# A change to a kernel

A Trainium2 kernel in raw Bass. Each change is traced through the code before it is run; then its result is given, and at the end why.

## The inputs

From the reference program:

~~~python
kernel_name = 'mk_xattn_ffn_d4_seqx_r8_612d60'
~~~

The reference program's inputs, by name, type and shape:

~~~text
x: float32 [8, 128, 128]
ctx_1024: float32 [8, 128, 128]
L0_xattn_wq_w: float32 [128, 128]
L0_xattn_wq_b: float32 [128]
L0_xattn_wk_w: float32 [128, 128]
L0_xattn_wk_b: float32 [128]
L0_xattn_wv_w: float32 [128, 128]
L0_xattn_wv_b: float32 [128]
L0_xattn_wo_w: float32 [128, 128]
L0_xattn_wo_b: float32 [128]
L0_ffn_Wg: float32 [128, 8]
L0_ffn_gamma: float32 [8, 128]
L0_ffn_beta: float32 [8, 128]
L0_ffn_W1: float32 [8, 128, 512]
L0_ffn_b1: float32 [8, 512]
L0_ffn_W2: float32 [8, 512, 128]
L0_ffn_b2: float32 [8, 128]
L1_xattn_Wk: float32 [128, 128]
L1_xattn_bk: float32 [128]
L1_xattn_Wv: float32 [128, 128]
L1_xattn_bv: float32 [128]
L1_xattn_Wq: float32 [16, 128, 128]
L1_xattn_bq: float32 [16, 128]
L1_xattn_Wo: float32 [2048, 128]
L1_xattn_bo: float32 [128]
L1_xattn_Wg: float32 [128, 512]
L1_xattn_bg: float32 [512]
L1_xattn_Wl: float32 [128, 512]
L1_xattn_bl: float32 [512]
L1_xattn_Wm: float32 [512, 128]
L1_xattn_bm: float32 [128]
L1_xattn_g1: float32 [128]
L1_xattn_b1: float32 [128]
L1_xattn_g2: float32 [128]
L1_xattn_b2: float32 [128]
L1_ffn_Wg: float32 [128, 16]
L1_ffn_bg: float32 [16]
L1_ffn_bias: float32 [16]
L1_ffn_W1: float32 [16, 128, 256]
L1_ffn_b1: float32 [16, 256]
L1_ffn_W2: float32 [16, 256, 128]
L1_ffn_b2: float32 [16, 128]
L2_xattn_Wq: float32 [128, 128]
L2_xattn_bq: float32 [128]
L2_xattn_Wk: float32 [128, 128]
L2_xattn_bk: float32 [128]
L2_xattn_Wv: float32 [128, 128]
L2_xattn_bv: float32 [128]
L2_xattn_Wo: float32 [128, 128]
L2_xattn_bo: float32 [128]
L2_ffn_router_w: float32 [8, 128]
L2_ffn_w_gate: float32 [8, 128, 512]
L2_ffn_w_up: float32 [8, 128, 512]
L2_ffn_w_down: float32 [8, 512, 128]
L3_xattn_w_sim: float32 [384]
L3_xattn_b_sim: float32 [1]
L3_xattn_W_qv: float32 [512, 128]
L3_xattn_b_qv: float32 [128]
L3_ffn_router_w: float32 [8, 128]
L3_ffn_router_b: float32 [8]
L3_ffn_w1: float32 [8, 128, 512]
L3_ffn_b1: float32 [8, 512]
L3_ffn_w2: float32 [8, 512, 128]
L3_ffn_b2: float32 [8, 128]
L3_ffn_gamma: float32 [128]
L3_ffn_beta: float32 [128]
~~~

## The kernel

This version passes the check below. Parts that the changes do not touch are left out, as marked.

~~~python
import concourse.bass as bass
from concourse import mybir
from contextlib import ExitStack
NB, P, D = 8, 128, 128
T = NB * P
H = 16
DH = D // H
E0, F0 = 8, 512
E1, F1 = 16, 256
E2, F2 = 8, 512
F3 = 512
FM = 512
# ... lines 13 to 17 left out
    at = 0
# ... lines 19 to 37 left out
def pipelined(eng, order, groups, iterations, close):
    for stage, n, back in stages(order, groups, True, False):
        stage(0, n)
    close()
    if iterations > 1:
        with eng.Fori(1, iterations) as it:
            for stage, n, back in stages(order, groups, True, True):
                stage(it - back, n)
            close()
    for stage, n, back in stages(order, groups, False, True):
        stage(iterations - 1, n)
    close()
class Steps:
    def __init__(self, eng, sem):
        self.eng, self.sem, self.n = eng, sem, 0
    def one(self):
        self.n += 1
        return 1
    def close(self):
        if self.n:
            self.eng.wait_ge(self.sem, self.n)
            self.eng.sem_inc(self.sem, -self.n)
            self.n = 0
def build(nc, x_in, ctx_in, ctxT_in, cols_in, rows_in, sq_in, w0_in, w1q_in, w1o_in, w1m_in, w1_in,
# ... lines 62 to 69 left out
    with ctx:
        def sb(name, shape, dt=F32):
            return ctx.enter_context(nc.sbuf_tensor(name, shape, dt))
        def sem(name):
            return ctx.enter_context(nc.semaphore(name))
        x = sb("x_tok", [P, NB, D])
        xn = sb("xn_tok", [P, NB, D])
        xnT = sb("xn_feat", [D, T])
        ctxT = sb("ctx_feat", [D, T])
        kT = sb("keys_feat", [D, T])
        qT = sb("queries_feat", [D, T])
        iv = sb("values_ctx", [P, NB, D])
        mv = sb("values_state", [P, NB, D])
        xm = iv
        ctx_tok = mv
        att = sb("att_tok", [P, NB, D])
# ... lines 86 to 104 left out
        qh = part(0, t=P)
        qmk = part(2, t=P)
# ... lines 107 to 121 left out
        in_hi = sb("input_hi", [D, 2, T], F32R)
# ... lines 123 to 126 left out
        wq1 = sb("wq1", [D, H, D])
        wo1 = sb("wo1", [D, H, D])
        headsT_hi, headsT_lo, headsT_hi32 = h_hi[:, 4:6, :], h_lo[:, 4:6, :], h_hi32[:, 4:6, :]
        wq_hi = (in_hi[:, 1, :], w_hi[:, 1, :])
        wq_lo = (in_lo[:, 1, :], w_lo[:, 1, :])
        wo_hi = (w2_hi[:, :, :].rearrange("p a t -> p (a t)"), h_hi[:, 6:8, :].rearrange("p a t -> p (a t)"))
        wo_lo = (w2_lo[:, :, :].rearrange("p a t -> p (a t)"), h_lo[:, 6:8, :].rearrange("p a t -> p (a t)"))
# ... lines 134 to 140 left out
        ones = sb("ones", [P, 1])
        neg_half = sb("neg_half", [P, NB])
        expert_no = sb("expert_number", [P, E1])
        stats = sb("stats", [P, NB, 6])
        mean_var = sb("mean_var", [P, NB, 2])
        var_eps = sb("var_eps", [P, NB])
        rstd = sb("rstd", [P, NB])
# ... lines 148 to 180 left out
        def col(name, i=0, n=1):
            at = COLS[name][0] + i
            return cols[:, bass.ds(at, n)] if not isinstance(at, int) else cols[:, at:at + n]
        def row(name):
            at, n = ROWS[name]
            return rows[:, at:at + n]
        def row_b(name):
            return row(name)[:, None, :].broadcast_to([P, NB, D])
        def w(name, i=0, n=None):
            at, size = SQS[name]
            return sq[:, at + i:at + i + (n or size)]
        banks = [ctx.enter_context(nc.psum_tensor(f"banks{i}", [P, 2, 512], F32)) for i in range(4)]
        bank = [banks[i // 2][:, i % 2, :] for i in range(8)]
        def b4(i):
            return bank[i][:, :].rearrange("p (a b) -> p a b", a=4)
# ... lines 196 to 214 left out
        var_ready = sem("var_ready")
        rstd_ready = sem("rstd_ready")
        norm_tok_ready = sem("norm_tok_ready")
        transposed = sem("transposed")
        feat_ready = sem("feat_ready")
        feat_ready_dve = sem("feat_ready_dve")
        projected = sem("projected")
        qkv_ready = sem("qkv_ready")
# ... lines 223 to 225 left out
        scores_done = sem("scores_done")
        neg_max_ready = sem("neg_max_ready")
        probs_ready = sem("probs_ready")
        probsT_done = sem("probsT_done")
        probsT_done_b = sem("probsT_done_b")
        inverse_wide_ready = sem("inverse_wide_ready")
        probsT_ready = sem("probsT_ready")
# ... lines 233 to 244 left out
        v_free = sem("v_free")
        v_ready = sem("v_ready")
# ... lines 247 to 261 stand in the diff
        wo_done = sem("wo_done")
        wo_free = sem("wo_free")
# ... lines 264 to 270 left out
        input_ready = sem("input_ready")
# ... lines 272 to 274 left out
        input_hi_ready = sem("input_hi_ready")
        w_in_ready = [sem("w_in_ready0"), sem("w_in_ready1")]
        w_in_free = [sem("w_in_free0"), sem("w_in_free1")]
        w_out_free = [sem("w_out_free0"), sem("w_out_free1")]
        y_done = sem("y_done")
# ... lines 280 to 288 stand in the diff
        y_copied = sem("y_copied")
        y_turned = sem("y_turned")
        y_read = sem("y_read")
# ... lines 292 to 428 left out
        def halves(eng, order, f, close, between={}, before_last=None, after_first=None):
# ... lines 430 to 534 left out
        def _(pool):
# ... lines 536 to 566 left out
            def inverse_roots(halves=(0, 1)):
                for half in halves:
                    four = slice(4 * half, 4 * half + 4)
                    pool.wait_ge(var_ready, 1)
                    pool.sem_inc(var_ready, -1)
                    pool.tensor_tensor(rstd[:, four], var_eps[:, four], neg_half[:, four], ALU.pow)\
                        .then_inc(rstd_ready, 1)
# ... lines 574 to 654 left out
            def mixed(f):
# ... lines 656 to 677 left out
                def scale(s, fc):
                    e, half, h = s // 2, s % 2, h_full[:, f.slot(s, fc), :]
                    pool.wait_ge(cw_wide_loaded[e % 2], f.wide_count(e))
                    pool.wait_ge(first_ready, f.first_count(s, fc))
                    pool.tensor_tensor(h, h, cw_wide[:, e % 2, half * 512:(half + 1) * 512], ALU.mult)\
                        .then_inc(scaled_ready, 1)
# ... lines 684 to 701 left out
            def mlp_rows():
                pool.wait_ge(rows_wanted, 1)
                pool.sem_inc(rows_wanted, -1)
                pool.tensor_tensor(mv[:, :, :], xm[:, :, :], row_b("bm1"), ALU.add).then_inc(rows_added, 1)
                pool.tensor_tensor(x[:, :, :], x[:, :, :], row_b("be2"), ALU.add).then_inc(rows_added, 1)
# ... lines 707 to 711 left out
            def low_heads(raw, hi, lo, k, count):
                pool.wait_ge(attn_rounded, count)
                pool.tensor_tensor(lo[k], head_group(raw, k), hi[k].bitcast(F32), ALU.subtract)\
                    .then_inc(attn_split, 1)
# ... lines 716 to 740 stand in the diff
                def mlp_weights(it, n):
                    part = slice(512 * (n // 2 % 2), 512 * (n // 2 % 2) + 512)
# ... lines 743 to 750 left out
                    else:
                        pool.wait_ge(st.sem, st.n)
                        pool.tensor_tensor(w_lo[:, 0, part], w_in[:, part], w_hi[:, 0, part], ALU.subtract)\
                            .then_inc(st.sem, st.one())
                    if n == 18:
# ... lines 756 to 767 stand in the diff
            inverse_roots()
            narrow_attention(False)
            split_weights(ffn0, 0)
# ... lines 771 to 779 stand in the diff
            inverse_roots((0, 0, 1, 1))
            split_weights(ffn1, 0)
            mixed(ffn1)
            inverse_roots()
# ... lines 784 to 792 left out
        def _(act):
            st = Steps(act, act_steps)
            def evacuate_transposed(dst, also=(), split=False, at=0):
                for half in range(2):
                    act.wait_ge(transposed, 1)
                    act.sem_inc(transposed, -1)
                    tokens = slice(half * 512, (half + 1) * 512)
                    act.activation(dst[:, tokens], bank[at + half][:, :], ACT.Copy).then_inc(st.sem, st.one())
                    if split:
# ... lines 802 to 804 left out
                        act.sem_inc(input_hi_ready, 1)
                act.wait_ge(st.sem, st.n)
                act.sem_inc(feat_ready, 1)
# ... lines 808 to 810 left out
            def enter_halves(f):
                def take(half):
                    act.wait_ge(transposed, 1)
                    act.sem_inc(transposed, -1)
                    tokens = slice(half * 512, (half + 1) * 512)
                    source = bank[f.entry_bank(half)][:, :]
                    act.activation(in_hi[:, 0, tokens], source, ACT.Copy).then_inc(st.sem, st.one())
                    act.activation(xnT[:, tokens], source, ACT.Copy).then_inc(st.sem, st.one())
                    act.wait_ge(st.sem, st.n)
                    act.sem_inc(input_hi_ready, 1)
                    act.sem_inc(feat_ready, 1)
                take(0)
                return take
            def narrow_attention(prune):
                def exps(it, n):
                    act.wait_ge(neg_max_ready, 1)
                    act.sem_inc(neg_max_ready, -1)
                    for i in range(8):
                        h = 8 * (n % 2) + i
                        act.activation(prob[:, n // 2 % 2, h, :], b8(n % 3)[:, i, :], ACT.Exp,
                                       bias=neg_max8[:, n % 4, i:i + 1],
# ... lines 832 to 835 left out
                    if not prune:
                        act.sem_inc(probs_ready, 1)
                def copy_first(it, n):
                    act.wait_ge(probsT_done, 1)
                    act.sem_inc(probsT_done, -1)
# ... lines 841 to 846 left out
                if prune:
                    pipelined(act, [(exps, range(UNITS), 1), (copy_first, range(UNITS), 3)], UNITS, 1, st.close)
                else:
                    pipelined(act, [(exps, range(UNITS), 1)], UNITS, 1, st.close)
            def round_heads():
                act.wait_ge(w1_attn_loaded, 32)
# ... lines 853 to 903 stand in the diff
                act.activation(gap_exp[:, :], gap[:, :], ACT.Exp).then_inc(gap_exp_ready, 1)
# ... lines 905 to 920 left out
            def mixed(f):
# ... lines 922 to 930 left out
                def high_part(s, fc):
                    j = f.slot(s, fc)
                    act.wait_ge(weighted_ready, f.weighted_count(s, fc))
                    if f.gated:
                        act.activation(h_hi[:, j, :], bank[f.up_bank(s, fc)][:, :], ACT.Copy).then_inc(hi_ready, 1)
# ... lines 936 to 993 left out
                for half in range(2):
                    act.wait_ge(outputs_done, f.outputs_count(f.steps - 2 + half))
                    act.activation(y_feat[:, 4 * half:4 * half + 4, :], b4(f.sums[half]), ACT.Copy)\
                        .then_inc(sums_ready, 1)
            act.wait_ge(cols_loaded, 16)
            evacuate_transposed(xnT)
            narrow_attention(False)
            evacuate_transposed(xnT)
# ... lines 1002 to 1016 stand in the diff
            evacuate_transposed(xnT)
            narrow_attention(True)
            mixed(ffn2)
            evacuate_transposed(xnT, also=[feat_ready_dve])
            for g in range(2):
                act.wait_ge(x3_neg, 1)
                act.sem_inc(x3_neg, -1)
                for i in range(4):
                    b = 4 * g + i
                    act.activation(prob[:, 0, b, :], b4(g)[:, i, :], ACT.Exp,
                                   bias=neg_max[:, g, i:i + 1], accum_out=z[:, 0, b:b + 1])\
# ... lines 1028 to 1038 left out
        def _(pe):
            def mm(o, l, rh, start=True, stop=True, **kw):
                return pe.matmul(o, l, rh, start=start, stop=stop, **kw)
            def transpose_half(half, src, at):
                pe.wait_ge(norm_tok_ready, 1)
                pe.sem_inc(norm_tok_ready, -1)
                for i in range(4):
                    t = pe.transpose(b4(at)[:, i, :], src[:, 4 * half + i, :], ident[:, :])
                t.then_inc(transposed, 1)
            def transpose_tiles(src):
                for half in range(2):
                    transpose_half(half, src, half)
            def project(weight, src, at, halves=(0, 1), done=projected):
# ... lines 1052 to 1059 stand in the diff
            def split_products(o, left, right, start, stop):
                mm(o, left(LOW), right(HIGH), start=start, stop=False)
                mm(o, left(HIGH), right(LOW), start=False, stop=False)
                return mm(o, left(HIGH), right(HIGH), start=False, stop=stop)
            def narrow_attention(prune):
                def scores(it, n):
# ... lines 1066 to 1077 left out
                    m.then_inc(scores_done, 1)
                def turn(it, n):
                    pe.wait_ge(probs_ready, 1)
                    pe.sem_inc(probs_ready, -1)
# ... lines 1082 to 1095 left out
                def values(it, n):
                    pe.wait_ge(probsT_ready, 2)
                    pe.sem_inc(probsT_ready, -2)
# ... lines 1099 to 1108 left out
                def turn_sums(it, n):
# ... lines 1110 to 1152 left out
            def wide_attention():
                def queries(it, n):
                    h, tokens = n % 16, slice(n // 16 * 512, n // 16 * 512 + 512)
# ... lines 1156 to 1249 stand in the diff
                m.then_inc(router_done, 1)
            def turn_weights(experts):
# ... lines 1252 to 1269 left out
            def ffn(f, b2=None, source=None, router=None):
                def hidden(i, n):
# ... lines 1272 to 1285 left out
                    tokens = slice(half * 512, (half + 1) * 512)
                    for fc in range(f.FC):
# ... lines 1288 to 1291 left out
                        elif f.gated and (begun or fc == 3):
                            pe.wait_ge(h_ready, f.FC + (fc == 3) if begun else 1)
                        at_bank = f.hidden_bank(n, fc)
                        m = split_products(bank[at_bank][:, :],
                                           lambda part: f.w1((w_lo, w_hi)[part], sub, fc),
# ... lines 1297 to 1304 stand in the diff
                                               True, True)
                        m.then_inc(h_done, 1)
                def output(i, n):
# ... lines 1308 to 1315 left out
                    for t in range(4):
                        tokens = slice(t * P, (t + 1) * P)
# ... lines 1318 to 1324 left out
                def routing():
                    if source is not None:
                        pe.wait_ge(feat_ready, 2)
                        pe.sem_inc(feat_ready, -2)
# ... lines 1329 to 1336 left out
            def mixed(f, b2, source, router):
                def hidden(s):
# ... lines 1339 to 1349 left out
                    tokens = slice(half * 512, (half + 1) * 512)
# ... lines 1351 to 1412 left out
                def output(s):
# ... lines 1414 to 1466 left out
            pe.wait_ge(feat_ready, 1)
            pe.sem_inc(feat_ready, -1)
            project(w("wq0"), xnT, 6)
            pe.wait_ge(qkv_ready, 1)
            pe.sem_inc(qkv_ready, -1)
# ... lines 1472 to 1474 left out
            pe.wait_ge(feat_ready, 1)
            pe.sem_inc(feat_ready, -1)
            transpose_tiles(att)
            pe.wait_ge(feat_ready, 1)
            pe.sem_inc(feat_ready, -1)
            ffn(ffn0, b2_0, None, w("r0"))
            pe.wait_ge(sq_rest_loaded, 16)
# ... lines 1482 to 1492 stand in the diff
            wide_attention()
            ffn(mlp1, None, iv)
            mixed(ffn1, b2_1, xn, w("r1"))
            project(w("wk2"), ctxT, 2)
            project_tok(w("wv2"), ctxT, 4)
            transpose_tiles(xn)
            pe.wait_ge(feat_ready, 1)
            pe.sem_inc(feat_ready, -1)
            project(w("wq2"), xnT, 6)
            pe.wait_ge(qkv_ready, 1)
            pe.sem_inc(qkv_ready, -1)
# ... lines 1504 to 1507 left out
            pe.wait_ge(feat_ready, 1)
            pe.sem_inc(feat_ready, -1)
# ... lines 1510 to 1557 left out
        def _(dve):
            st = Steps(dve, dve_steps)
            def norm_stats(half, src, eps):
                batches = range(4 * half, 4 * half + 4)
                four = slice(4 * half, 4 * half + 4)
                dve.wait_ge(st.sem, st.n)
                for b in batches:
                    dve.bn_stats(stats[:, b, :], src[:, b, :]).then_inc(st.sem, st.one())
                dve.wait_ge(st.sem, st.n)
                for b in batches:
                    dve.bn_aggr(mean_var[:, b, :], stats[:, b, :]).then_inc(st.sem, st.one())
                dve.wait_ge(st.sem, st.n)
                dve.tensor_scalar(var_eps[:, four], mean_var[:, four, 1], eps, None, ALU.add)\
                    .then_inc(st.sem, st.one())
                dve.wait_ge(st.sem, st.n)
                dve.sem_inc(var_ready, 1)
            def norm_apply(half, src, dst, give=None, gamma=None, shift=None, meanwhile=None):
                batches = range(4 * half, 4 * half + 4)
                if gamma:
                    for b in batches:
                        dve.scalar_tensor_tensor(src[:, b, :], src[:, b, :], mean_var[:, b, 0:1],
                                                 row(gamma), ALU.subtract, ALU.mult)\
                            .then_inc(st.sem, st.one())
                    dve.wait_ge(st.sem, st.n)
                if meanwhile:
                    meanwhile()
                dve.wait_ge(rstd_ready, 1)
                dve.sem_inc(rstd_ready, -1)
                for b in batches:
                    if gamma:
                        dve.scalar_tensor_tensor(dst[:, b, :], src[:, b, :], rstd[:, b:b + 1], shift(b),
                                                 ALU.mult, ALU.add).then_inc(st.sem, st.one())
                    else:
                        dve.tensor_scalar(dst[:, b, :], src[:, b, :], mean_var[:, b, 0:1], rstd[:, b:b + 1],
                                          ALU.subtract, ALU.mult).then_inc(st.sem, st.one())
                dve.wait_ge(st.sem, st.n)
                if give:
                    dve.sem_inc(give, 1)
# ... lines 1596 to 1622 left out
            def copy_values(dst, at, bias):
                for half in range(2):
                    dve.wait_ge(projected, 1)
                    dve.sem_inc(projected, -1)
                    dve.tensor_tensor(dst[:, 4 * half:4 * half + 4, :], b4(at + half),
                                      row(bias)[:, None, :].broadcast_to([P, 4, D]), ALU.add)\
                        .then_inc(st.sem, st.one())
            def narrow_attention(prune):
# ... lines 1631 to 1707 left out
                def keep_values(it, n):
# ... lines 1709 to 1712 left out
                    dve.tensor_tensor(v_kept[:, :, :, :].rearrange("p b h c -> p (b h) c"),
                                      v_wide[:, :, :, :].rearrange("p b h c -> p (b h) c"),
                                      bank[7][:, 0:2 * H][:, :, None].broadcast_to([P, 2 * H, 32]),
                                      ALU.mult).then_inc(st.sem, st.one())
# ... lines 1717 to 1732 left out
            def attention_output():
                dve.wait_ge(x_bias_ready, 1)
                dve.sem_inc(x_bias_ready, -1)
                for half in range(2):
# ... lines 1737 to 1739 left out
                    dve.tensor_tensor(part, part, b4(2 + half), ALU.add).then_inc(st.sem, st.one())
                    norm_stats(half, x, 1e-5)
            def mlp_norm(half, *args):
# ... lines 1743 to 1770 stand in the diff
                    dve.wait_ge(st.sem, st.n)
                    dve.tensor_tensor(m, m, own, ALU.max).then_inc(st.sem, st.one())
                    dve.wait_ge(st.sem, st.n)
# ... lines 1774 to 1786 stand in the diff
                        .then_inc(st.sem, st.one())
                    dve.wait_ge(st.sem, st.n)
# ... lines 1789 to 1828 stand in the diff
                lg = logits[:, :, 0:experts]
# ... lines 1830 to 1852 left out
                dve.tensor_scalar(w_a[:, :], gap_exp[:, :], 1.0, None, ALU.add).then_inc(st.sem, st.one())
# ... lines 1854 to 1856 left out
                dve.tensor_tensor(w_b[:, :], w_a[:, :], gap_exp[:, :], ALU.mult).then_inc(st.sem, st.one())
# ... lines 1858 to 1891 left out
            def split_input(half):
                tokens = slice(half * 512, (half + 1) * 512)
                dve.wait_ge(input_hi_ready, 1)
                dve.sem_inc(input_hi_ready, -1)
                dve.tensor_tensor(in_lo[:, 0, tokens], xnT[:, tokens], in_hi[:, 0, tokens],
                                  ALU.subtract).then_inc(input_ready, 1)
            def scaled_input(e, sub):
                for half in range(2):
                    tokens = slice(half * 512, (half + 1) * 512)
# ... lines 1901 to 1906 left out
            def ffn(f, finish, between={}, before_last=None):
# ... lines 1908 to 1922 left out
                def output(i, n):
# ... lines 1924 to 2009 left out
            def residual_into(dst):
                def finish(e, n, ps):
                    part = dst[:, 4 * n:4 * n + 4, :]
                    dve.tensor_tensor(part, part, ps, ALU.add).then_inc(st.sem, st.one())
# ... lines 2014 to 2027 left out
            dve.sem_inc(qkv_ready, 1)
# ... lines 2029 to 2039 left out
            def weights0():
                route(E0, [], give=[cw_ready])
                dve.tensor_tensor(cw_sum[:, :], w_a[:, :], w_b[:, :], ALU.add).then_inc(st.sem, st.one())
                dve.wait_ge(st.sem, st.n)
                for b in range(NB):
                    dve.scalar_tensor_tensor(x[:, b, :], xn[:, b, :], cw_sum[:, b:b + 1], x[:, b, :],
                                             ALU.mult, ALU.add).then_inc(st.sem, st.one())
                dve.wait_ge(st.sem, st.n)
            def last_half():
                add_biases()
                norm_stats(0, x, 1e-5)
            ffn(ffn0, combine, {0: weights0, 2: lambda: copy_weights(E0)}, last_half)
            dve.wait_ge(input_ready, 2)
# ... lines 2053 to 2063 stand in the diff
            def block_norm(half):
                norm_half(half, mv, x, 1e-6, None, "g2", x_of)
                if half == 1:
                    split_input(0)
                norm_half(half, x, xn, 1e-5, norm_tok_ready)
# ... lines 2069 to 2086 left out
            dve.sem_inc(qkv_ready, 1)
# ... lines 2088 to 2114 left out
            for g in range(2):
                dve.wait_ge(x3_sims, 1)
                dve.sem_inc(x3_sims, -1)
                four = slice(4 * g, 4 * g + 4)
# ... lines 2119 to 2124 left out
            for g in range(2):
                dve.wait_ge(x3_exp, 1)
                dve.sem_inc(x3_exp, -1)
                four = slice(4 * g, 4 * g + 4)
# ... lines 2129 to 2249 left out
~~~

## The check

Each version is built for the chip and then run in the instruction-level simulator with its race detector on. The run must end, and the outputs must be finite and agree with the reference within bounds. A version can fail by a data race, a semaphore race, a deadlock, NaN or inf, wrong values, a read of memory that it has not written, or a refusal by the build. The simulator fills memory that was never written with NaN and refuses most reads of bytes that still belong to an earlier tile.

## Change 1, to the kernel above

~~~diff
--- before.py
+++ after.py
@@ -247,15 +247,16 @@
         probsT_copied = sem("probsT_copied")
         y_attn_done = sem("y_attn_done")
         heads_q_done = sem("heads_q_done")
-        q_free = sem("q_free")
         qh_ready = sem("qh_ready")
-        qh_ready_pool = sem("qh_ready_pool")
+        wide_scores_done = sem("wide_scores_done")
+        wide_max_ready = sem("wide_max_ready")
+        wide_probs_ready = sem("wide_probs_ready")
+        wide_probsT_done = sem("wide_probsT_done")
+        wide_probsT_ready = sem("wide_probsT_ready")
         qmk_ready = sem("qmk_ready")
-        probs_ready_dve = sem("probs_ready_dve")
         self_w_ready = sem("self_w_ready")
         mva_ready = sem("mva_ready")
         pv_done = sem("pv_done")
-        own_free = sem("own_free")
         heads_ready = sem("heads_ready")
         headsT_done = sem("headsT_done")
         headsT_ready = sem("headsT_ready")
@@ -280,9 +281,7 @@
         y_free = sem("y_free")
         projected_act = sem("projected_act")
         keys_ready = sem("keys_ready")
-        state_keys_ready = sem("state_keys_ready")
         state_values_ready = sem("state_values_ready")
-        state_values_read = sem("state_values_read")
         attn_rounded = sem("attn_rounded")
         attn_split = sem("attn_split")
         headsT_hi_ready = sem("headsT_hi_ready")
@@ -716,25 +715,21 @@
             def wide_attention():
                 def self_products(it, n):
                     if n % 16 == 0:
-                        pool.wait_ge(state_keys_ready, 1)
-                        pool.sem_inc(state_keys_ready, -1)
-                    pool.wait_ge(qh_ready_pool, 1)
-                    pool.sem_inc(qh_ready_pool, -1)
+                        pool.wait_ge(keys_ready, 3 + n // 16)
+                    pool.wait_ge(qh_ready, n + 1)
                     tok = slice(n // 16 * 512, n // 16 * 512 + 512)
                     pool.tensor_tensor(scratch[:, 2 + n % 2, :], scratch[:, n % 2, :], qT[:, tok], ALU.mult)\
                         .then_inc(qmk_ready, 1)
                 def self_values(it, n):
-                    if n == 0:
-                        pool.wait_ge(state_values_ready, 1)
-                        pool.sem_inc(state_values_ready, -1)
-                    pool.wait_ge(self_w_ready, 1)
-                    pool.sem_inc(self_w_ready, -1)
+                    if n % 16 == 0:
+                        pool.wait_ge(state_values_ready, 1 + n // 16)
+                    pool.wait_ge(self_w_ready, n + 1)
                     four = slice(n // 16 * 4, n // 16 * 4 + 4)
                     pool.tensor_tensor(mva[:, n % 2, :, :], mv[:, four, :],
                                        self_w[:, n % 2, :, None].broadcast_to([P, 4, D]), ALU.mult)\
                         .then_inc(mva_ready, 1)
                 def add_row(it, n):
-                    four = slice(0, 4) if n == 6 else slice(4, 8)
+                    four = slice(0, 4) if n == 9 else slice(4, 8)
                     pool.tensor_tensor(xn[:, four, :], xn[:, four, :],
                                        row("bo1")[:, None, :].broadcast_to([P, 4, D]), ALU.add)\
                         .then_inc(x_bias_ready, 1)
@@ -756,12 +751,12 @@
                         pool.wait_ge(st.sem, st.n)
                         pool.sem_inc(w_in_ready[0], 1)
                         pool.sem_inc(w_loaded_free, 1)
-                pipelined(pool, [(lambda it, n: inverse_roots((0,)), (15,), 8), (self_values, range(32), 2),
-                                 (self_products, range(32), 0),
-                                 (lambda it, n: low_heads(wq1, wq_hi, wq_lo, 1, 2), (1,), 0),
-                                 (lambda it, n: low_heads(wo1, wo_hi, wo_lo, 0, 3), (2,), 0),
-                                 (lambda it, n: low_heads(wo1, wo_hi, wo_lo, 1, 4), (4,), 0),
-                                 (add_row, (6, 8), 0), (mlp_weights, (12, 14, 16, 18), 0)],
+                pipelined(pool, [(lambda it, n: inverse_roots((0,)), (15,), 12), (self_values, range(32), 4),
+                                 (self_products, range(32), 1),
+                                 (lambda it, n: low_heads(wo1, wo_hi, wo_lo, 0, 3), (3,), 0),
+                                 (lambda it, n: low_heads(wq1, wq_hi, wq_lo, 1, 2), (5,), 0),
+                                 (lambda it, n: low_heads(wo1, wo_hi, wo_lo, 1, 4), (7,), 0),
+                                 (add_row, (9, 11), 0), (mlp_weights, (12, 14, 16, 18), 0)],
                           32, 1, st.close)
             for sub in range(2):
                 pool.sem_inc(w_in_free[sub], 1)
@@ -771,9 +766,8 @@
             inverse_roots()
             inverse_roots()
             split_other_experts(ffn0)
-            inverse_roots((0,))
             low_heads(wq1, wq_hi, wq_lo, 0, 1)
-            inverse_roots((1,))
+            inverse_roots()
             wide_attention()
             inverse_roots((1,))
             mlp_rows()
@@ -853,51 +847,45 @@
                 for raw, hi in ((wq1, wq_hi), (wo1, wo_hi)):
                     for k in range(2):
                         act.activation(hi[k], head_group(raw, k), ACT.Copy).then_inc(attn_rounded, 1)
-            def evacuate_keys(dst, at):
+            def evacuate_context_keys():
                 for half in range(2):
-                    act.wait_ge(projected_act, 1)
-                    act.sem_inc(projected_act, -1)
-                    act.activation(dst[:, half * 512:(half + 1) * 512], bank[at + half][:, :], ACT.Identity,
-                                   bias=col("bk1")).then_inc(st.sem, st.one())
-            def take_tokens(at):
-                for half in range(2):
-                    act.wait_ge(transposed, 1)
-                    act.sem_inc(transposed, -1)
-                    tokens = slice(half * 512, (half + 1) * 512)
-                    for dst in (in_hi[:, 0, tokens], xnT[:, tokens]):
-                        act.activation(dst, bank[at + half][:, :], ACT.Copy).then_inc(st.sem, st.one())
-                    act.wait_ge(st.sem, st.n)
-                    act.sem_inc(input_hi_ready, 1)
-                    act.sem_inc(feat_ready, 1)
+                    act.wait_ge(projected_act, half + 1)
+                    act.activation(kT[:, half * 512:(half + 1) * 512], bank[2 + half][:, :], ACT.Identity,
+                                   bias=col("bk1")).then_inc(keys_ready, 1)
+            def evacuate_state_keys(it, half):
+                act.wait_ge(projected_act, half + 3)
+                act.activation(qT[:, half * 512:(half + 1) * 512], bank[2 + half][:, :], ACT.Identity,
+                               bias=col("bk1")).then_inc(keys_ready, 1)
+            def take_tokens(it, half):
+                act.wait_ge(transposed, 1)
+                act.sem_inc(transposed, -1)
+                tokens = slice(half * 512, (half + 1) * 512)
+                act.activation(xnT[:, tokens], bank[4 + half][:, :], ACT.Copy).then_inc(feat_ready, 1)
+                act.activation(in_hi[:, 0, tokens], bank[4 + half][:, :], ACT.Copy)\
+                    .then_inc(input_hi_ready, 1)
             def wide_attention():
                 def copy_probsT(it, n):
-                    act.wait_ge(probsT_done, 1)
-                    act.sem_inc(probsT_done, -1)
+                    act.wait_ge(wide_probsT_done, n + 1)
                     act.activation(probT[:, 0, 4 * (n % 2):4 * (n % 2) + 4, :], b4(3), ACT.Copy)\
-                        .then_inc(probsT_ready, 1)
+                        .then_inc(wide_probsT_ready, 1)
                 def round_headsT(it, n):
-                    act.wait_ge(headsT_done, 1)
-                    act.sem_inc(headsT_done, -1)
+                    act.wait_ge(headsT_done, n + 1)
                     act.activation(headsT_hi[:, n % 2, :], bank[5][:, :], ACT.Copy).then_inc(headsT_hi_ready, 1)
                 def copy_sums(it, n):
-                    act.wait_ge(wo_done, 1)
-                    act.sem_inc(wo_done, -1)
+                    act.wait_ge(wo_done, 1 + n // 16)
                     act.activation(y_wide, bank[6][:, :], ACT.Copy).then_inc(y_copied, 1)
                 def exps(it, n):
-                    act.wait_ge(neg_max_ready, 1)
-                    act.sem_inc(neg_max_ready, -1)
+                    act.wait_ge(wide_max_ready, n + 1)
                     for i in range(4):
                         act.activation(prob[:, 0, 4 * (n % 2) + i, :], b4(1 + n % 2)[:, i, :],
                                        ACT.Exp, bias=neg_max[:, n % 8, i:i + 1], scale=SC1,
                                        accum_out=z[:, 0, 4 * (n % 2) + i:4 * (n % 2) + i + 1])\
-                            .then_inc(st.sem, st.one())
+                            .then_inc(wide_probs_ready, 1)
                     act.activation(self_exp[:, n % 2, :], self_arg[:, n % 2, :], ACT.Exp)\
-                        .then_inc(st.sem, st.one())
-                    act.wait_ge(st.sem, st.n)
-                    act.sem_inc(probs_ready, 1)
-                    act.sem_inc(probs_ready_dve, 1)
-                pipelined(act, [(round_headsT, range(32), 5), (copy_probsT, range(32), 3),
-                                (copy_sums, (15, 31), 6), (exps, range(32), 1)], 32, 1, st.close)
+                        .then_inc(wide_probs_ready, 1)
+                pipelined(act, [(take_tokens, (1,), 0), (evacuate_state_keys, (1,), 0),
+                                (round_headsT, range(32), 5), (copy_probsT, range(32), 3),
+                                (exps, range(32), 2), (copy_sums, (15, 31), 6)], 32, 1, st.close)
             def router_exp():
                 act.wait_ge(gap_ready, 1)
                 act.sem_inc(gap_ready, -1)
@@ -1002,15 +990,9 @@
             evacuate_transposed(kT, also=[feat_ready_dve])
             ffn(ffn0, False)
             round_heads()
-            evacuate_keys(kT, 2)
-            act.wait_ge(st.sem, st.n)
-            act.sem_inc(keys_ready, 1)
-            take_tokens(4)
-            evacuate_keys(qT, 2)
-            act.wait_ge(st.sem, st.n)
-            act.sem_inc(state_keys_ready, 2)
-            act.sem_inc(keys_ready, 1)
-            st.close()
+            evacuate_context_keys()
+            take_tokens(0, 0)
+            evacuate_state_keys(0, 0)
             wide_attention()
             ffn(mlp1)
             mixed(ffn1)
@@ -1052,8 +1034,8 @@
                 for half in halves:
                     mm(bank[at + half][:, :], weight, src[:, half * 512:(half + 1) * 512])\
                         .then_inc(done, 1)
-            def project_tok(weight, src, at):
-                for b in range(NB):
+            def project_tok(weight, src, at, halves=(0, 1)):
+                for b in range(4 * halves[0], 4 * halves[-1] + 4):
                     m = mm(b4(at + b // 4)[:, b % 4, :], src[:, b * P:(b + 1) * P], weight)
                     if b % 4 == 3:
                         m.then_inc(projected, 1)
@@ -1156,94 +1138,77 @@
                     if n % 16 == 0:
                         pe.wait_ge(input_ready, 1)
                         pe.sem_inc(input_ready, -1)
-                    if n in (0, 8):
-                        pe.wait_ge(attn_split, 1 + n // 8)
-                    pe.wait_ge(q_free, 1)
-                    pe.sem_inc(q_free, -1)
+                    if n == 0:
+                        pe.wait_ge(attn_split, 1)
+                    elif n == 8:
+                        pe.wait_ge(attn_split, 3)
                     split_products(bank[0][:, :], lambda part: head_part((wq_lo, wq_hi)[part], h),
                                    lambda part: (in_lo, in_hi)[part][:, 0, tokens], True, True)\
                         .then_inc(heads_q_done, 1)
+                def turn_state(it, n):
+                    transpose_half(1, xn, 5)
                 def state_rest(it, n):
                     pe.wait_ge(feat_ready, 1)
                     pe.sem_inc(feat_ready, -1)
                     project(w("wk1"), xnT, 2, (1,), projected_act)
-                    project_tok(w("wv1"), xnT, 4)
+                    project_tok(w("wv1"), xnT, 4, (0,))
+                    pe.wait_ge(keys_ready, 4)
+                    project_tok(w("wv1"), xnT, 4, (1,))
+                def self_scores(it, n):
+                    if n > 0:
+                        pe.wait_ge(wide_max_ready, n)
+                    pe.wait_ge(qmk_ready, n + 1)
+                    for i in range(4):
+                        at = 4 * (n % 2) + i
+                        m = mm(bank[7][:, at:at + 1], qmk[:, n % 2, i, :], ones[:, :])
+                    m.then_inc(wide_scores_done, 1)
                 def scores(it, n):
-                    if n == 0:
-                        pe.wait_ge(qkv_ready, 1)
-                        pe.sem_inc(qkv_ready, -1)
-                    if n == 1:
-                        pe.wait_ge(keys_ready, 1)
-                        pe.sem_inc(keys_ready, -1)
-                    pe.wait_ge(qh_ready, 1)
-                    pe.sem_inc(qh_ready, -1)
+                    pe.wait_ge(qh_ready, n + 1)
                     for i in range(4):
                         b = n // 16 * 4 + i
                         mm(b4(1 + n % 2)[:, i, :], qh[:, n % 2, i, :], kT[:, b * P:(b + 1) * P])
-                    pe.wait_ge(qmk_ready, 1)
-                    pe.sem_inc(qmk_ready, -1)
-                    pe.wait_ge(own_free, 1)
-                    pe.sem_inc(own_free, -1)
-                    for i in range(4):
-                        at = 4 * (n % 2) + i
-                        m = mm(bank[7][:, at:at + 1], qmk[:, n % 2, i, :], ones[:, :])
-                    m.then_inc(scores_done, 1)
                 def turn(it, n):
-                    pe.wait_ge(probs_ready, 1)
-                    pe.sem_inc(probs_ready, -1)
+                    pe.wait_ge(wide_probs_ready, 5 * (n + 1))
                     if n == 20:
                         pe.wait_ge(y_read, 1)
-                        pe.sem_inc(y_read, -1)
                     for i in range(4):
                         t = pe.transpose(b4(3)[:, i, :], prob[:, 0, 4 * (n % 2) + i, :], ident[:, :])
-                    t.then_inc(probsT_done, 1)
+                    t.then_inc(wide_probsT_done, 1)
                 def values(it, n):
                     if n == 0:
-                        pe.wait_ge(state_values_read, 1)
-                        pe.sem_inc(state_values_read, -1)
-                    else:
-                        pe.wait_ge(heads_ready, 1)
-                    pe.wait_ge(probsT_ready, 1)
-                    pe.sem_inc(probsT_ready, -1)
+                        pe.wait_ge(state_values_ready, 2)
+                    pe.wait_ge(wide_probsT_ready, n + 1)
                     for i in range(4):
                         m = mm(b4(4)[:, i, :], probT[:, 0, 4 * (n % 2) + i, :], iv[:, n // 16 * 4 + i, :])
                     m.then_inc(pv_done, 1)
                 def turn_heads(it, n):
-                    pe.wait_ge(heads_ready, 1)
-                    pe.sem_inc(heads_ready, -1)
-                    if n > 0:
-                        pe.wait_ge(headsT_ready, 1)
+                    pe.wait_ge(heads_ready, 4 * (n + 1))
                     for i in range(4):
                         t = pe.transpose(b4(5)[:, i, :], heads[:, n % 2, i, :], ident[:, :])
                     t.then_inc(headsT_done, 1)
                 def output(it, n):
                     h = n % 16
-                    pe.wait_ge(headsT_ready, 1)
-                    pe.sem_inc(headsT_ready, -1)
-                    if n in (0, 8):
-                        pe.wait_ge(attn_split, 3 + n // 8)
-                    if n == 16:
+                    if n == 0:
+                        pe.wait_ge(attn_split, 2)
+                    elif n == 8:
+                        pe.wait_ge(attn_split, 4)
+                    elif n == 16:
                         pe.wait_ge(y_copied, 1)
+                    pe.wait_ge(headsT_ready, n + 1)
                     m = split_products(bank[6][:, :], lambda part: head_part((wo_lo, wo_hi)[part], h),
                                        lambda part: (headsT_lo, headsT_hi)[part][:, n % 2, :],
                                        h == 0, h == H - 1)
                     if h == H - 1:
                         m.then_inc(wo_done, 1)
                 def turn_sums(it, n):
-                    pe.wait_ge(y_copied, 1)
-                    pe.sem_inc(y_copied, -1)
+                    pe.wait_ge(y_copied, 1 + n // 16)
                     for i in range(4):
                         t = pe.transpose(b4(3)[:, i, :], y_wide[:, i * P:(i + 1) * P], ident[:, :])
                     t.then_inc(y_turned, 1)
-                pe.sem_inc(q_free, 1)
-                pipelined(pe, [(queries, range(32), 0), (state_rest, (0,), 0), (scores, range(32), 1),
-                               (output, range(32), 6), (values, range(32), 3), (turn_sums, (15, 31), 7),
-                               (turn_heads, range(32), 4), (turn, range(32), 2)],
-                          32, 1, lambda: None)
-                pe.wait_ge(q_free, 1)
-                pe.sem_inc(q_free, -1)
-                pe.wait_ge(own_free, 1)
-                pe.sem_inc(own_free, -1)
+                pipelined(pe, [(queries, range(32), 0), (turn_state, (0,), 0), (self_scores, range(32), 1),
+                               (output, range(32), 6), (turn_heads, range(32), 4), (values, range(32), 3),
+                               (turn_sums, (15, 31), 7), (turn, range(32), 2), (scores, range(32), 0),
+                               (state_rest, (0,), 1)], 32, 1, lambda: None)
             def route(weight, experts, src, at=7):
                 for b in range(NB):
                     m = mm(bank[at][:, b * experts:(b + 1) * experts], src[:, b * P:(b + 1) * P], weight)
@@ -1297,8 +1262,7 @@
                                            lambda part: (in_lo, in_hi)[part][:, at, tokens], True, True)
                         if f.gated:
                             if not begun and fc == 0:
-                                pe.wait_ge(y_read, 1)
-                                pe.sem_inc(y_read, -1)
+                                pe.wait_ge(y_read, 2)
                             m = split_products(bank[3 + at_bank][:, :],
                                                lambda part: f.up((w_lo, w_hi)[part], sub, fc),
                                                lambda part: (in_lo, in_hi)[part][:, at, tokens],
@@ -1482,11 +1446,10 @@
             project(w("wk1"), ctxT, 2, (0, 1), projected_act)
             pe.wait_ge(y_free, 4)
             pe.sem_inc(y_free, -4)
+            project_tok(w("wv1"), ctxT, 6, (0,))
             transpose_half(0, xn, 4)
-            project_tok(w("wv1"), ctxT, 6)
-            transpose_half(1, xn, 5)
-            pe.wait_ge(keys_ready, 1)
-            pe.sem_inc(keys_ready, -1)
+            project_tok(w("wv1"), ctxT, 6, (1,))
+            pe.wait_ge(keys_ready, 2)
             pe.wait_ge(feat_ready, 1)
             pe.sem_inc(feat_ready, -1)
             project(w("wk1"), xnT, 2, (0,), projected_act)
@@ -1743,28 +1706,24 @@
                 norm_half(half, att, xm, 1e-6, norm_tok_ready, "g1", lambda b: row("be1"), *args)
             def wide_attention():
                 def queries(it, n):
-                    dve.wait_ge(heads_q_done, 1)
-                    dve.sem_inc(heads_q_done, -1)
+                    dve.wait_ge(heads_q_done, n + 1)
                     dve.tensor_scalar(scratch[:, n % 2, :], bank[0][:, :], col("bq1", n % 16), None, ALU.add)\
-                        .then_inc(st.sem, st.one())
-                    dve.wait_ge(st.sem, st.n)
-                    dve.sem_inc(qh_ready, 1)
-                    dve.sem_inc(qh_ready_pool, 1)
-                    dve.sem_inc(q_free, 1)
+                        .then_inc(qh_ready, 1)
                 def state_values(it, n):
-                    copy_values(mv, 4, "bv1")
-                    dve.wait_ge(st.sem, st.n)
-                    dve.sem_inc(state_values_ready, 1)
-                    dve.sem_inc(state_values_read, 1)
+                    for half in range(2):
+                        dve.wait_ge(projected, 1)
+                        dve.sem_inc(projected, -1)
+                        dve.tensor_tensor(mv[:, 4 * half:4 * half + 4, :], b4(4 + half),
+                                          row("bv1")[:, None, :].broadcast_to([P, 4, D]), ALU.add)\
+                            .then_inc(state_values_ready, 1)
+                def second_tokens(it, n):
                     split_input(1)
                 def low_headsT(it, n):
-                    dve.wait_ge(headsT_hi_ready, 1)
-                    dve.sem_inc(headsT_hi_ready, -1)
+                    dve.wait_ge(headsT_hi_ready, n + 1)
                     dve.tensor_tensor(headsT_lo[:, n % 2, :], bank[5][:, :], headsT_hi32[:, n % 2, :],
                                       ALU.subtract).then_inc(headsT_ready, 1)
                 def maxima(it, n):
-                    dve.wait_ge(scores_done, 1)
-                    dve.sem_inc(scores_done, -1)
+                    dve.wait_ge(wide_scores_done, n + 1)
                     own = bank[7][:, 4 * (n % 2):4 * (n % 2) + 4]
                     m = row_max[:, n % 2, :]
                     dve.tensor_reduce(m, b4(1 + n % 2), X_AX, ALU.max).then_inc(st.sem, st.one())
@@ -1774,13 +1733,9 @@
                     dve.tensor_scalar(neg_max[:, n % 8, :], m, -SC1, None, ALU.mult).then_inc(st.sem, st.one())
                     dve.wait_ge(st.sem, st.n)
                     dve.scalar_tensor_tensor(self_arg[:, n % 2, :], own, SC1, neg_max[:, n % 8, :],
-                                             ALU.mult, ALU.add).then_inc(st.sem, st.one())
-                    dve.wait_ge(st.sem, st.n)
-                    dve.sem_inc(neg_max_ready, 1)
-                    dve.sem_inc(own_free, 1)
+                                             ALU.mult, ALU.add).then_inc(wide_max_ready, 1)
                 def weights(it, n):
-                    dve.wait_ge(probs_ready_dve, 1)
-                    dve.sem_inc(probs_ready_dve, -1)
+                    dve.wait_ge(wide_probs_ready, 5 * (n + 1))
                     four = slice(4 * (n % 2), 4 * (n % 2) + 4)
                     total, inv = z[:, 1, four], r[:, 0, 4 * (n % 4):4 * (n % 4) + 4]
                     dve.tensor_tensor(total, z[:, 0, four], self_exp[:, n % 2, :], ALU.add)\
@@ -1789,40 +1744,57 @@
                     dve.reciprocal(inv, total).then_inc(st.sem, st.one())
                     dve.wait_ge(st.sem, st.n)
                     dve.tensor_tensor(self_w[:, n % 2, :], self_exp[:, n % 2, :], inv, ALU.mult)\
-                        .then_inc(st.sem, st.one())
-                    dve.wait_ge(st.sem, st.n)
-                    dve.sem_inc(self_w_ready, 1)
+                        .then_inc(self_w_ready, 1)
                 def heads_out(it, n):
-                    dve.wait_ge(pv_done, 1)
-                    dve.sem_inc(pv_done, -1)
-                    dve.wait_ge(mva_ready, 1)
-                    dve.sem_inc(mva_ready, -1)
+                    dve.wait_ge(mva_ready, n + 1)
+                    dve.wait_ge(pv_done, n + 1)
                     for i in range(4):
                         dve.scalar_tensor_tensor(heads[:, n % 2, i, :], b4(4)[:, i, :],
                                                  r[:, 0, 4 * (n % 4) + i:4 * (n % 4) + i + 1],
                                                  mva[:, n % 2, i, :], ALU.mult, ALU.add)\
-                            .then_inc(st.sem, st.one())
-                    dve.wait_ge(st.sem, st.n)
-                    dve.sem_inc(heads_ready, 1)
+                            .then_inc(heads_ready, 1)
                 def residual(it, n):
                     four = slice(n // 16 * 4, n // 16 * 4 + 4)
                     if n == 15:
                         dve.wait_ge(x_bias_ready, 2)
                         dve.sem_inc(x_bias_ready, -2)
-                    dve.wait_ge(y_turned, 1)
-                    dve.sem_inc(y_turned, -1)
-                    dve.tensor_tensor(att[:, four, :], xn[:, four, :], b4(3), ALU.add)\
-                        .then_inc(st.sem, st.one())
-                    dve.wait_ge(st.sem, st.n)
-                    dve.sem_inc(y_read, 1)
+                    dve.wait_ge(y_turned, 1 + n // 16)
+                    dve.tensor_tensor(att[:, four, :], xn[:, four, :], b4(3), ALU.add).then_inc(y_read, 1)
+                    if n == 31:
+                        dve.wait_ge(y_read, 2)
+                def statistics(it, b):
+                    dve.wait_ge(y_read, 1)
+                    for i in (b, b + 1):
+                        dve.bn_stats(stats[:, i, :], att[:, i, :]).then_inc(st.sem, st.one())
+                def variance(it, n):
+                    dve.wait_ge(st.sem, st.n)
+                    for b in range(4):
+                        dve.bn_aggr(mean_var[:, b, :], stats[:, b, :]).then_inc(st.sem, st.one())
+                    dve.wait_ge(st.sem, st.n)
+                    dve.tensor_scalar(var_eps[:, 0:4], mean_var[:, 0:4, 1], 1e-6, None, ALU.add)\
+                        .then_inc(var_ready, 1)
+                def centre(it, b):
+                    dve.wait_ge(st.sem, st.n)
+                    for i in (b, b + 1):
+                        dve.scalar_tensor_tensor(att[:, i, :], att[:, i, :], mean_var[:, i, 0:1], row("g1"),
+                                                 ALU.subtract, ALU.mult).then_inc(st.sem, st.one())
+                def scale(it, b):
+                    dve.wait_ge(st.sem, st.n)
+                    if b == 0:
+                        dve.wait_ge(rstd_ready, 1)
+                        dve.sem_inc(rstd_ready, -1)
+                    for i in (b, b + 1):
+                        dve.scalar_tensor_tensor(xm[:, i, :], att[:, i, :], rstd[:, i:i + 1], row("be1"),
+                                                 ALU.mult, ALU.add).then_inc(st.sem, st.one())
+                    if b == 2:
+                        dve.wait_ge(st.sem, st.n)
+                        dve.sem_inc(norm_tok_ready, 1)
                 st.close()
-                dve.sem_inc(own_free, 1)
-                pipelined(dve, [(heads_out, range(32), 4), (queries, range(32), 0), (state_values, (0,), 0),
-                                (low_headsT, range(32), 5), (weights, range(32), 2), (maxima, range(32), 1),
-                                (residual, (15, 31), 7),
-                                (lambda it, n: norm_stats(0, att, 1e-6), (15,), 8),
-                                (lambda it, n: norm_apply(0, att, xm, norm_tok_ready, "g1", lambda b: row("be1")),
-                                 (15,), 9)], 32, 1, st.close)
+                pipelined(dve, [(low_headsT, range(32), 5), (heads_out, range(32), 4), (weights, range(32), 3),
+                                (queries, range(32), 0), (state_values, (0,), 2), (maxima, range(32), 1),
+                                (second_tokens, (0,), 2), (residual, (15, 31), 7),
+                                (statistics, (0, 2), 23), (variance, (0,), 26), (centre, (0, 2), 27),
+                                (scale, (0, 2), 30)], 32, 1, st.close)
             def route(experts, biases, give=(), at=7):
                 dve.wait_ge(router_done, 1)
                 dve.sem_inc(router_done, -1)
@@ -2053,11 +2025,9 @@
             dve.sem_inc(input_ready, -2)
             norm_apply(0, x, xn, norm_tok_ready)
             norm_stats(1, x, 1e-5)
+            split_input(0)
             norm_apply(1, x, xn, norm_tok_ready)
-            split_input(0)
             copy_values(iv, 6, "bv1")
-            dve.wait_ge(st.sem, st.n)
-            dve.sem_inc(qkv_ready, 1)
             wide_attention()
             mlp_norm(1, lambda: split_input(0))
             dve.sem_inc(rows_wanted, 1)
~~~

### Trace

1. The diff, in order.
- Semaphores: six removed (`q_free`, `qh_ready_pool`, `probs_ready_dve`, `own_free`, `state_keys_ready`, `state_values_read`), five `wide_*` added.
- Pool: absolute counts; `self_values` delay 4, `self_products` delay 1; `low_heads` at slots 3, 5, 7; `add_row` at 9, 11; one `inverse_roots((0,))` moves behind `low_heads(..., 0, 1)`.
- ACT: keys and tokens evacuated with increments on the activations (banks 2 to 5); `exps` delay 2, ticking `wide_probs_ready` 5 times.
- PE: `project_tok` takes halves; `turn_state`, `self_scores`, `scores` at delay 0, `turn_heads` before `values`; the waits on `q_free`, `own_free`, `state_values_read` and `headsT_ready` inside `turn_heads` go. The MLP waits for `y_read` 2.
- DVE: new order, `weights` delay 3, the norm cut into four stages, `split_input(0)` before `norm_apply(1)`.

2. Counts. In slot t, a stage with delay d handles n = t-d. `attn_split` is ticked for wq k0, wo k0, wq k1, wo k1, so 1..4. PE asks 1 (queries 0), 3 (queries 8), 2 (output 0), 4 (output 8): each matches its operand. `attn_rounded` runs wq0, wq1, wo0, wo1; pool asks 1, 3, 2, 4. These agree.

3. Entry. PE projects context keys into banks 2, 3, then values half 0 into bank 6, then `transpose_half(0, xn, 4)`. DVE needs `input_hi_ready` for `split_input(0)` before `norm_apply(1)`. Circular? Half 1 of `xn` is first needed by `turn_state` in slot 0; the half 0 transpose needs only `norm_apply(0)`. No cycle. The early split also makes PE consume the first `norm_tok_ready` before the second is given.

4. Single-use counters. `transposed` rises again in `turn_state` after PE took `feat_ready`, which ACT gave after its decrement. The second `input_hi_ready` lies behind `queries(0)`, whose `input_ready` comes after DVE's decrement. The second `input_ready` is in DVE slot 2, after `heads_q_done` 3, hence after PE's decrement. Ordered.

5. `take_tokens`: xnT ticks `feat_ready`, in_hi ticks `input_hi_ready`. DVE reads both after only the second. Is xnT complete? Both are ACT instructions of equal size, xnT first; the Trainium skill's PSUM page calls the ScalarE and VectorE queues strict FIFO. The later tick then follows the earlier write. The sequencer hazard described there concerns nops, and these ticks sit on engine instructions. This is the kind of order the version leans on.

6. Slots 0 and 1. `scores(0)` writes bank 1 after `qh_ready` 1, and kT is covered by `keys_ready` 2. Slot 1: `self_scores(0)` writes bank 7, last read by `copy_values(iv, 6)`. DVE's `st.close()` precedes `queries(0)`, and `qmk_ready` 1 follows `qh_ready` 1: closed. `scores(1)` writes bank 2, where state keys half 0 lay: pool's `keys_ready` 3 precedes that `qmk_ready`. `state_rest` writes bank 3 (context read finished at 2) and bank 4, whose in_hi read precedes `input_ready`. Bank 5 waits for `keys_ready` 4, behind both token copies on ACT.

7. Can slot 1 hang? ACT wants `projected_act` 4 from `state_rest`. PE reaches it after `self_scores(0)` (pool, `keys_ready` 3, already given) and `scores(1)` (`qh_ready` 2, DVE slot 1). It then waits for `keys_ready` 4, which that projection releases. It runs.

8. `scores(n)` rewrites bank 1+n%2. In slot n, `turn(n-2)` comes first and waits for 5(n-1) probabilities, so `exps(n-2)` and `maxima(n-2)` are done. Bank 0: `scores(n-1)` waited for `qh_ready` n before `queries(n)`. Bank 7: `wide_max_ready` n orders `maxima(n-1)`, replacing `own_free`.

9. Scratch. DVE `queries(n)` overwrites scratch[n%2]. `heads_q_done` n+1 is behind `scores(n-2)` and behind `self_scores(n-2)`, which waited for pool's product n-2. The qmk half is protected by the same chain through `qh_ready` n+1.

10. Bank 5 lost its explicit wait. `turn_heads(n)` needs `low_headsT(n-1)` finished, while `output(n-2)` covers only n-2. Is it exposed? `turn_heads(n)` waits for `heads_ready` 4(n+1), from `heads_out(n)` in DVE slot n+4, and the DVE list puts `low_headsT` (n-1) before it in that slot. FIFO execution closes the DVE read; its `headsT_hi_ready` n closes ACT's. headsT[n%2] is rewritten after `headsT_done` n+1, with `output(n-2)` earlier on PE.

11. Bank 4: `values(n)` follows `turn_heads(n-1)`, with `heads_ready` 4n. First trip: `state_values_ready` 2. Bank 3: `turn(n)` follows `values(n-1)`, which waited for `wide_probsT_ready` n. Slot 22: output(16) and turn_sums see `y_copied` 1, given by ACT in slot 21; `turn(20)` waits for `y_read` 1, and DVE slot 22 needs only PE work issued before that turn.

12. Small buffers. z and self_exp: `exps(n)` follows `maxima(n)`, DVE slot n+1, after `weights(n-2)` in that slot. self_arg: `maxima(n)` follows PE's `turn(n-2)`. self_w: `heads_out(n-1)` waits for `mva_ready` n before `weights(n)`. mva: `self_w_ready` n+1 comes after `heads_out(n-2)`. r has four slots: before `weights(n)`, `heads_out(n-1)` waits for `pv_done` n, which PE gives after `turn_heads(n-4)` waited for `heads_ready` 4(n-3). prob and probT follow the PE order of `turn(n-2)` and `values(n-2)`.

13. Norm. residual(15) is slot 22; statistics 23 and 25; variance 26; pool's roots 15+12 = 27; centre 27 and 29; scale 30 and 32. Pool blocks in slot 27 for slot 26's variance, whose DVE slot needs `mva_ready` 23 from pool slot 26: no cycle. `xm` is `iv`: scale writes blocks 0..3 at slot 30, and their last reader `values(15)` was PE slot 18, seen through `pv_done` 16. `add_row` changes xn long after the transposes and before residual, by `x_bias_ready` 2.

14. Tail. Output(31) and turn_sums(31) cover banks 5 and 6. Bank 3 is read under `y_read` 2, which the MLP's up product awaits. The removed tail waits on banks 0 and 7 are covered by `scores(31)` and `turn(31)`. Counters stay nonzero; whether hidden narrow-attention lines use `pv_done` or `heads_ready` is left out, though the plainly shared names got `wide_` versions.

15. Weighing: no fault was found. The riskiest access is the bank 5 rewrite in `turn_heads`, closed by `heads_ready` with `(low_headsT, range(32), 5)` first in DVE's order. What remains is the reliance on in-order completion per engine and the unseen users of the uncleared counters. The forecast is a pass.

Verdict before the run: it passes the check (chance of passing: 80 in 100).

### Result

The version passed the check. It also gave the right result on a Trainium2 chip.

## Why change 1 passed

A near version failed with a data race:

~~~text
RaceCondition: Single-core race (core 0)
READ(xn_feat) without proper synchronization with prior op WRITE(xn_feat) which is Activation instruction #207, but this READ is only synchronized with Activation instructions through #206.
Prior Instruction I-1808 : ACT Activation out=[dt.float32@xn_feat_set:[[1024, 128], [1, 512]]] in=[dt.float32@banks2_set:[[1024, 128], [1, 512]], 0, 1, 0] func=ActivationFunctionType.Copy  update:S[feat_ready]++1
Current Instruction I-8716 : DVE TensorTensor out=[dt.float32r@input_lo_set:[[2048, 128], [1, 512]]] in=[dt.float32@xn_feat_set:[[1024, 128], [1, 512]], dt.float32r@input_hi_set:[[2048, 128], [1, 512]]] op=AluOpType.subtract  update:S[input_ready]++1
~~~

From that version to this one (the hunks that bear on the fault; 7 others are left out):

~~~diff
--- before.py
+++ after.py
@@ -861,7 +861,7 @@
                 act.sem_inc(transposed, -1)
                 tokens = slice(half * 512, (half + 1) * 512)
+                act.activation(xnT[:, tokens], bank[4 + half][:, :], ACT.Copy).then_inc(feat_ready, 1)
                 act.activation(in_hi[:, 0, tokens], bank[4 + half][:, :], ACT.Copy)\
                     .then_inc(input_hi_ready, 1)
-                act.activation(xnT[:, tokens], bank[4 + half][:, :], ACT.Copy).then_inc(feat_ready, 1)
             def wide_attention():
                 def copy_probsT(it, n):
~~~

The tightest place is `take_tokens`. DVE's `split_input` reads both `xnT` and `in_hi`, yet it waits only for `input_hi_ready`. In this version the `xnT` activation, which ticks `feat_ready`, is issued first, and the `in_hi` activation, which ticks `input_hi_ready`, second. Waiting for the second therefore also covers the first.

The near version had the two swapped. Its message names exactly this pair: the read of `xn_feat` by the subtract into `input_lo` follows Activation instructions "only" through #206, while the write of `xn_feat`, with `update:S[feat_ready]++1`, is #207. The wait stopped one instruction short.

The deciding rule is that a wait on an ACT instruction's completion tick covers earlier ACT instructions, not later ones. The message shows the checker counting this way. The skill's PSUM page calls the ScalarE queue strict FIFO and says engine-attached updates fire on completion. It does not state separately that the writes of two activations complete in order, but the chip run also gave the right result.

The other dropped waits are covered by absolute counts and by the order of the stages. For example, `heads_ready` at 4(n+1) follows `low_headsT` of n-1, which stands first in DVE's slot n+4, so bank 5 can be rewritten.

The trace in hindsight. The forecast was right. Step 5 decided it: it asked whether `xnT` is complete when DVE waits only for `input_hi_ready`, and closed that by issue order, the point on which the near version failed. The last step ranked bank 5 as riskiest. That access is ordered as step 10 says, but the failure of the near version shows that `take_tokens` in step 5 was at least as tight. One detail of step 13 is wrong: `scale` writes blocks 0 and 1 at slot 30 and blocks 2 and 3 only at slot 32, which does not change its conclusion. Step 14 rested on left-out lines for other users of `pv_done` and `heads_ready`; the pass settles that doubt for the checker and the correct output shows no harm on the chip. The reliance on per-engine order in steps 5 and 10 is accepted by the checker.

To carry over. When separate waits are replaced by ticks on individual activations, check that a reader of two buffers waits on the tick of the one issued last on that engine. A wait on the earlier tick leaves the later write unordered.
